# A change to a kernel

A Trainium2 kernel in raw Bass. Each change is traced through the code before it is run; then its result is given, and at the end why.

## The inputs

From the reference program:

~~~python
kernel_name = 'mk_seq_postln_d1_jaxref_r8_b17c87'
_drawn_inputs = setup_inputs
def setup_inputs(seed: int=0):
    np.random.seed(seed)
    _w = jnp.asarray
    def _L0_attn_setup():
        import jax, jax.numpy as jnp
        import numpy as np
        B, N, D = (8, 128, 512)
        H = 8
        HEAD_DIM = D // H
        E = HEAD_DIM // H
        key = jax.random.key(seed)
        ks = jax.random.split(key, 7)
        s = 0.02
        return {'x': jax.random.normal(ks[0], (B, N, D), dtype=jnp.float32), 'Wqk_w': jax.random.normal(ks[1], (2 * HEAD_DIM, D), dtype=jnp.float32) * s, 'Wqk_b': jnp.zeros((2 * HEAD_DIM,), dtype=jnp.float32), 'Wv_w': jax.random.normal(ks[2], (HEAD_DIM, D), dtype=jnp.float32) * s, 'Wv_b': jnp.zeros((HEAD_DIM,), dtype=jnp.float32), 'Wo_w': jax.random.normal(ks[3], (D, HEAD_DIM), dtype=jnp.float32) * s, 'Wo_b': jnp.zeros((D,), dtype=jnp.float32)}
    _L0_attn_in = _L0_attn_setup()
    def _L0_ffn_setup():
        import jax, jax.numpy as jnp
        import numpy as np
        H = 512
        I = 1792
        G = 128
        def dequant(q, s, g=G):
            O, In = q.shape
            return (q.reshape(O, In // g, g).astype(s.dtype) * s[:, :, None]).reshape(O, In)
        key = jax.random.key(seed)
        ks = jax.random.split(key, 7)
        x = jax.random.normal(ks[0], (2, 256, H), dtype=jnp.float32)
        def mk_qlinear(kq, ksc, out_d, in_d):
            q = jax.random.randint(kq, (out_d, in_d), -8, 8, dtype=jnp.int32)
            s = jax.random.uniform(ksc, (out_d, in_d // G), dtype=jnp.float32, minval=0.005, maxval=0.02)
            return (q, s)
        gate_q, gate_s = mk_qlinear(ks[1], ks[2], I, H)
        up_q, up_s = mk_qlinear(ks[3], ks[4], I, H)
        down_q, down_s = mk_qlinear(ks[5], ks[6], H, I)
        return {'x': x, 'gate_q': gate_q, 'gate_s': gate_s, 'up_q': up_q, 'up_s': up_s, 'down_q': down_q, 'down_s': down_s}
    _L0_ffn_in = _L0_ffn_setup()
    _d = {'L0_attn_x': _L0_attn_in['x'], 'L0_attn_Wqk_w': _L0_attn_in['Wqk_w'], 'L0_attn_Wqk_b': _L0_attn_in['Wqk_b'], 'L0_attn_Wv_w': _L0_attn_in['Wv_w'], 'L0_attn_Wv_b': _L0_attn_in['Wv_b'], 'L0_attn_Wo_w': _L0_attn_in['Wo_w'], 'L0_attn_Wo_b': _L0_attn_in['Wo_b'], 'L0_ffn_gate_q': _L0_ffn_in['gate_q'], 'L0_ffn_gate_s': _L0_ffn_in['gate_s'], 'L0_ffn_up_q': _L0_ffn_in['up_q'], 'L0_ffn_up_s': _L0_ffn_in['up_s'], 'L0_ffn_down_q': _L0_ffn_in['down_q'], 'L0_ffn_down_s': _L0_ffn_in['down_s']}
    _x0 = _d['L0_attn_x']
    _d['L0_attn_x'] = jax.random.normal(jax.random.fold_in(jax.random.key(seed), 1), (2, 1024, 512), dtype=_x0.dtype)
    del _x0
    return _d
def setup_inputs(seed=0):
    import zlib
    import numpy as np
    out = dict(_drawn_inputs(seed))
    spreads = {'L0_attn_Wqk_b': (0.0, 0.8), 'L0_attn_Wv_b': (0.0, 0.8), 'L0_attn_Wo_b': (0.0, 0.1)}
    factors = {'L0_attn_Wqk_w': 8.0, 'L0_attn_Wv_w': 8.0, 'L0_attn_Wo_w': 8.0}
    for name, (base, spread) in spreads.items():
        noise = np.random.default_rng([zlib.crc32(name.encode()), seed]).standard_normal(out[name].shape)
        drawn = base * np.exp(spread * noise) if base else spread * noise
        out[name] = jnp.asarray(drawn.astype(out[name].dtype))
    for name, factor in factors.items():
        out[name] = (out[name] * factor).astype(out[name].dtype)
    return out
~~~

## The kernel

This version passes the check below. Parts that the changes do not touch are left out, as marked.

~~~python
from contextlib import ExitStack
import numpy as np
import concourse.bass as bass
from concourse import mybir
ALU = mybir.AluOpType
ACT = mybir.ActivationFunctionType
F32 = mybir.dt.float32
F16 = mybir.dt.float16
BF16 = mybir.dt.bfloat16
AX = mybir.AxisListType
P = 128
B, N, D = 2, 1024, 512
T = B * N
H, E = 8, 8
HD = H * E
I = 1792
C = D // P
G = I // P
TB = 512
NB = T // TB
BT = TB // P
KT = N // P
SLOTS = 12
KR = SLOTS * E
MROW = 9 * E
VC = 32
HG = 4
NG = H // HG
STEPS = NG * KT
ALL = NB * STEPS
FG = HG * BT * 2
FIRST = NB * NG * FG
# ... lines 33 to 39 stand in the diff
    ctx = ExitStack()
    with ctx:
        def sb(name, shape, dt):
            return ctx.enter_context(nc.sbuf_tensor(name, shape, dt))
        def sem(name):
            return ctx.enter_context(nc.semaphore(name))
        stack = [sb(f"stack{b}", [P, 2, H * N], BF16) for b in range(B)]
# ... lines 47 to 53 stand in the diff
        vst = [arena[:, 2 + b, :].rearrange("p (k h v) -> p k h v", k=KT, h=H) for b in range(B)]
        x1t = [arena[:, k, :].bitcast(F16).rearrange("p (s c n) -> p s c n", s=2, c=C) for k in range(NB)]
        x1 = sb("x1", [P, T // P, D], F32)
        qkf = x1[:, 8:10, :].rearrange("p a n -> p (a n)")
        res1 = x1[:, 10:12, :].rearrange("p a n -> p (a n)")
        part = [x1[:, 12 + i, :].bitcast(BF16) for i in range(3)]
        vtmp = x1[:, 15, :]
# ... lines 61 to 81 stand in the diff
        avt = sb("avt", [P, 2, TB], F32)
        att = sb("att", [P, BT, KR], F32)
        attT = sb("attT", [KR, TB], F32)
        rec = sb("rec", [P, BT, HG], F32)
        mxh = sb("mxh", [P, 2, HG * BT, 2], F32)
        mx = sb("mx", [P, 2, HG * BT], F32)
        mres = sb("mres", [HG * BT, 2, P], F32)
        mp = sb("mp", [HG * BT, 2, 3, P], BF16)
        st = sb("st", [P, BT, 6], F32)
        mv = sb("mv", [P, BT, 2], F32)
        veps = sb("veps", [P, BT], F32)
# ... lines 93 to 99 stand in the diff
        s_bqk = sem("qk_bias_loaded")
        s_wv = sem("v_weights_loaded")
        s_wo = sem("out_weights_loaded")
        s_x = [sem(f"x_loaded{b}") for b in range(B)]
        s_gu = sem("gate_up_loaded")
        s_sc = sem("ffn_scales_loaded")
# ... lines 106 to 124 left out
        s_mld = [sem(f"max_rows_in_stack{g}") for g in range(NG)]
        s_scf = sem("scores_full")
        s_exp = sem("exp_done")
        s_av = sem("av_step_done")
        s_ave = sem("av_evacuated")
        s_rec = sem("denominators_inverted")
        s_bn = sem("ln_stats_of_tile")
        s_st = sem("ln_mean_variance_ready")
        s_ve = sem("ln_variance_plus_eps")
        s_rstd = sem("ln_inverse_ready")
# ... lines 135 to 152 stand in the diff
        s_out = sem("output_stored")
        block = ctx.enter_context(nc.Block())
        def ring_at(n):
            first = [("first", AHEAD + 4 * n + j, 0) for j in range(4) if AHEAD + 4 * n + j < FIRST]
            other = []
            f, r = divmod(n + 3, KT)
            if r == 0 and f < NB * NG:
                other.append(("M", f, 0))
            f, r = divmod(n - 9, KT)
# ... lines 162 to 164 left out
            if 0 <= u < NB - 1:
# ... lines 166 to 169 left out
                if r in X1T_AT:
                    other.append(("x1T", u, X1T_AT.index(r)))
            return first[0:2] + other + first[2:4]
        WO_AT, X1T_AT = (4, 6, 7, 8), (12, 13, 14, 15)
# ... lines 174 to 189 stand in the diff
            return "act" if use[0] in ("attT", "x1T") else "dve"
        read_counts = []
        for i, use in enumerate(ring_order):
            read_counts.append(1 + sum(reader(other) == reader(use) for other in ring_order[:i]))
        def wait_read(engine, *use):
            engine.wait_ge(s_rr[reader(use)], read_counts[ring_index[use]])
        def wait_ring_read(engine, end):
            for name in ("dve", "act"):
                engine.wait_ge(s_rr[name], sum(reader(use) == name for use in ring_order[:end]))
        def k_slot(engine, b, i, j, done):
            r = (3 * i + j) * E
            engine.dma_start(ks[b][r:r + E, :, :], part[j][HD:2 * HD, :]).then_inc(done, 16)
        def q_slot(engine, b, i, j, block, done):
# ... lines 203 to 228 stand in the diff
                for k in range(2):
                    if b == 0 and k == 0:
                        sp.dma_start(wqk_s[:], wqkT).then_inc(s_wqk, 16)
                    for c in range(C):
                        q0 = (2 * b + k) * TB
                        sp.dma_start(xt[k][:, c, :], xT[c, :, q0:q0 + TB]).then_inc(s_xt[k][c], 16)
# ... lines 235 to 254 left out
            def max_rows(f):
                u, g = divmod(f, NG)
                sp.wait_ge(s_mrow, f + 1)
                sp.wait_ge(s_rf, ring_count("first", (f + 1) * FG - 1, 0))
                b, k = divmod(u, N // TB)
                for i in range(3):
                    dst = qs[b][MROW + i:MROW + i + 1, k, g * HG:(g + 1) * HG, :]
                    sp.dma_start(dst, mp[:, f % 2, i, :]).then_inc(s_mld[g], 16)
            max_rows(0)
            sp.dma_start(gs_s[:], gs).then_inc(s_sc, 16)
            sp.dma_start(us_s[:], us).then_inc(s_sc, 16)
# ... lines 266 to 285 left out
        def _(pool):
# ... lines 287 to 297 left out
            def inverse(n, tiles=slice(0, BT)):
                pool.wait_ge(s_st, n + 1)
                nc.gpsimd.tensor_scalar(veps[:, tiles], mv[:, tiles, 1], EPS, None, ALU.add).then_inc(s_ve, 1)
                pool.wait_ge(s_ve, n + 1)
                nc.gpsimd.tensor_tensor(rstd[:, tiles], veps[:, tiles], mhalf[:, tiles], ALU.pow).then_inc(s_rstd, 1)
# ... lines 303 to 311 left out
            for c in range(C):
                pool.dma_start(wg[:, c, :], gq[c]).then_inc(s_gu, 16)
                pool.dma_start(wu[:, c, :], uq[c]).then_inc(s_gu, 16)
# ... lines 315 to 320 left out
            nc.gpsimd.tensor_tensor(res1, qkf, part[0], ALU.subtract).then_inc(s_split, 1)
# ... lines 322 to 324 left out
            nc.gpsimd.tensor_tensor(part[2], res1, part[1], ALU.subtract).then_inc(s_parts, 1)
# ... lines 326 to 332 left out
                    q_slot(pool, 1, i, j, 1, s_stq[1])
            def x1_low(u, c):
                pool.wait_ge(s_hi, u * C + c + 1)
# ... lines 336 to 343 stand in the diff
                    pool.wait_ge(s_scf, 2 * ALL // B)
# ... lines 345 to 385 stand in the diff
        def _(act):
            def project(b):
                for k in range(2):
# ... lines 389 to 391 left out
                    nc.scalar.activation(qkf[:, k * TB:(k + 1) * TB], bank[k], ACT.Identity, bias=bqk_s[:])\
# ... lines 393 to 398 left out
                nc.scalar.activation(vtmp, bank[2], ACT.Identity, bias=bv_s[:]).then_inc(s_projr, 1)
            def exps(n):
                for pair in range(2):
                    pi = 2 * n + pair
                    act.wait_ge(s_scf, pi + 1)
                    if n >= 2:
                        act.wait_ge(s_av, n - 1)
                    nc.scalar.activation(pbuf[:, pi % 4, :].rearrange("p (a n) -> p a n", a=2),
                                         ps[:, 2 * (pi % 2):2 * (pi % 2) + 2, :], ACT.Exp).then_inc(s_exp, 1)
            def av_out(f):
                act.wait_ge(s_av, (f + 1) * KT)
                if f >= 2:
                    act.wait_ge(s_rf, ring_count("avT", f - 2, 0))
                nc.scalar.activation(avt[:, f % 2, :], bank[AVB], ACT.Copy).then_inc(s_ave, 1)
            def x1_high(u, c):
                act.wait_ge(s_rf, ring_count("x1T", u, c))
                if u == 2:
                    act.wait_ge(s_av, 2 * STEPS)
                nc.scalar.activation(x1t[u][:, 0, c, :], ring_bank("x1T", u, c), ACT.Copy).then_inc(s_hi, 1)
                if u:
                    act.wait_ge(s_lo, C * (u - 1) + c + 1)
                nc.scalar.activation(x32[:, c, :], ring_bank("x1T", u, c), ACT.Copy).then_inc(s_rr["act"], 1)
            def att_out(u):
                act.wait_ge(s_rf, ring_count("attT", u, 0))
                nc.scalar.activation(attT[:], ring_bank("attT", u, 0)[0:KR, :], ACT.Copy).then_inc(s_rr["act"], 1)
            def ring_use(kind, u, k):
                if kind == "x1T":
                    x1_high(u, k)
                if kind == "attT":
                    att_out(u)
# ... lines 429 to 433 left out
            for n in range(ALL):
                exps(n)
                if n and n % KT == 0:
                    av_out(n // KT - 1)
# ... lines 438 to 492 stand in the diff
                def qk(k, c):
                    pe.wait_ge(s_xt[k][c], 16 * (b + 1))
                    if b and c == 0:
                        pe.wait_ge(s_projr, 3 * b)
                    mm = nc.tensor.matmul(bank[k], wqk_s[:, c, :], xt[k][:, c, :], start=(c == 0), stop=(c == C - 1))
                    if c == C - 1:
                        mm.then_inc(s_proj, 1)
                def v(c):
                    for k in range(2):
                        mm = nc.tensor.matmul(bank[2][k * HD:(k + 1) * HD, :], wv_s[:, c, :], xt[k][:, c, :],
                                              start=(c == 0), stop=(c == C - 1))
                    if c == C - 1:
                        mm.then_inc(s_proj, 1)
                def vt():
# ... lines 507 to 511 left out
                    for t in range(BT):
                        mm = nc.tensor.transpose(bank[3][:, t * P:(t + 1) * P], vtmp[:, t * P:(t + 1) * P], ident[:])
                    mm.then_inc(s_vt, 1)
                return [(qk, k, c) for k in range(2) for c in range(C)] + [(v, c) for c in range(C)] + [(vt,)]
            def first_pass(n):
                u, r = divmod(n, H * BT * 2)
                h, r = divmod(r, BT * 2)
                qt, half = divmod(r, 2)
                b, k = divmod(u, N // TB)
# ... lines 521 to 523 left out
                elif n % (4 * FG) == 0:
                    pe.wait_ge(s_stk[b], 16 * 18)
                elif n % (2 * FG) == 0:
                    pe.wait_ge(s_stq[b], 16 * 9)
                nc.tensor.matmul(ring_bank("first", n, 0), qs[b][:, k, h, qt * P:(qt + 1) * P],
# ... lines 529 to 538 stand in the diff
                    return
                if kind == "M":
                    pe.wait_ge(s_mxc, u + 1)
                    mm = nc.tensor.transpose(dst[0:HG * BT, 0:P], mx[:, u % 2, :], ident[:])
                elif kind == "avT":
                    pe.wait_ge(s_ave, u + 1)
                    for t in range(BT):
                        mm = nc.tensor.transpose(dst[:, t * P:(t + 1) * P], avt[:, u % 2, t * P:(t + 1) * P], ident[:])
                elif kind == "attT":
                    wait_read(pe, "avT", NG * u + 1, 0)
                    for t in range(BT):
                        mm = nc.tensor.transpose(dst[0:KR, t * P:(t + 1) * P], att[:, t, :], ident[:])
                elif kind == "wo":
                    if k == 0:
                        pe.wait_ge(s_wo, 16)
# ... lines 554 to 560 stand in the diff
                mm.then_inc(s_rf, 1)
            def scores(n, pair):
                u, s = divmod(n, STEPS)
                g, kt = divmod(s, KT)
                b, k = divmod(u, N // TB)
# ... lines 566 to 572 left out
                for j in range(2):
                    h = g * HG + 2 * pair + j
                    mm = nc.tensor.matmul(bank[2 * (pi % 2) + j], ks[b][:, h, kt * P:(kt + 1) * P],
                                          qs[b][:, k, h, :], start=True, stop=True)
                mm.then_inc(s_scf, 1)
            def av(n):
# ... lines 579 to 584 left out
                if kt == 0 and n:
                    pe.wait_ge(s_ave, n // KT)
                for j in range(HG):
                    mm = nc.tensor.matmul(bank[AVB][j * VC:(j + 1) * VC, :], vst[b][:, kt, g * HG + j, :],
                                          pbuf[:, (2 * n + j // 2) % 4, (j % 2) * TB:(j % 2 + 1) * TB],
                                          start=(kt == 0), stop=(kt == KT - 1))
                mm.then_inc(s_av, 1)
# ... lines 592 to 603 left out
            for n in range(ALL):
                uses = ring_at(n)
                late = max(1, len(uses) - (2 if len(uses) >= 4 else 0))
                scores(n, 0)
                for use in uses[0:1]:
                    ring_use(*use)
                scores(n, 1)
                for use in uses[1:late + 1]:
                    ring_use(*use)
                if n:
                    av(n - 1)
# ... lines 615 to 675 stand in the diff
            nc.vector.memset(att[:], 0.0).then_inc(s_zero, 1)
            nc.vector.memset(arena[:, 2:4, :], 0.0).then_inc(s_zero, 1)
# ... lines 678 to 681 left out
            def split(k):
                cols = slice(k * TB, (k + 1) * TB)
# ... lines 684 to 693 left out
            def place_v(b):
                dve.wait_ge(s_vt, b + 1)
                for k in range(2):
                    src = bank[3].rearrange("p (t k h e) -> p t k h e", t=BT, k=2, h=H)[:, :, k, :, :]
                    nc.vector.tensor_copy(vst[b][:, k * BT:(k + 1) * BT, :, 0:E], src).then_inc(s_vc, 1)
            def reduce(n):
                f, r = divmod(n, HG * BT * 2)
                qh, half = divmod(r, 2)
                dve.wait_ge(s_rf, ring_count("first", n, 0))
                nc.vector.tensor_reduce(mxh[:, f % 2, qh, half:half + 1], ring_bank("first", n, 0), AX.X, ALU.max)\
                  .then_inc(s_rr["dve"], 1)
            def combine(f):
                wait_read(dve, "first", (f + 1) * FG - 1, 0)
# ... lines 707 to 710 left out
            def split_max(f):
                dve.wait_ge(s_rf, ring_count("M", f, 0))
                if f >= 2:
                    dve.wait_ge(s_mld[f % NG], 16 * 3 * (f // NG))
# ... lines 715 to 717 left out
                nc.vector.tensor_tensor(mres[:, 0, :], rows, mp[:, f % 2, 0, :], ALU.subtract).then_inc(s_rr["dve"], 1)
# ... lines 719 to 725 left out
            def normalise(f):
                dve.wait_ge(s_rf, ring_count("avT", f, 0))
                g = f % NG
                src = ring_bank("avT", f, 0).rearrange("p (t h v) -> p t h v", t=BT, h=HG)
                nc.vector.reciprocal(rec[:], src[:, :, :, E]).then_inc(s_rec, 1)
                dve.wait_ge(s_rec, f + 1)
                dst = att[:, :, g * HG * E:(g + 1) * HG * E].rearrange("p t (h e) -> p t h e", h=HG)
                nc.vector.tensor_tensor(dst, src[:, :, :, 0:E], rec[:].unsqueeze(3).to_broadcast([P, BT, HG, E]),
                                        ALU.mult).then_inc(s_rr["dve"], 1)
            def add_attention(u, t):
                dve.wait_ge(s_rf, ring_count("wo", u, t))
                if t == 0:
                    dve.wait_ge(s_x[u * TB // N], 16)
                x1_t = x1[:, u * BT + t, :]
                nc.vector.tensor_tensor(x1_t, ring_bank("wo", u, t), x1_t, ALU.add).then_inc(s_rr["dve"], 1)
                wait_read(dve, "wo", u, t)
# ... lines 742 to 760 stand in the diff
            def ring_use(kind, u, k):
                if kind == "first":
                    reduce(u)
                    if (u + 1) % FG == 0:
                        combine(u // FG)
                elif kind == "M":
                    split_max(u)
                elif kind == "avT":
                    normalise(u)
                elif kind == "wo":
                    add_attention(u, k)
            for n, use in enumerate(before):
                ring_use(*use)
                if n == AHEAD - 2:
                    place_v(1)
            for n in range(ALL):
                for use in ring_at(n):
# ... lines 778 to 841 stand in the diff
                x1_t = x1[:, (NB - 1) * BT + k, :]
                dve.wait_ge(s_rstd, 2 * NB + k)
                nc.vector.tensor_scalar(x1_t, x1_t, mv[:, k, 0:1], rstd[:, k:k + 1], ALU.subtract, ALU.mult)\
                  .then_inc(s_res, 1)
def kernel(L0_attn_x, L0_attn_Wqk_w, L0_attn_Wqk_b, L0_attn_Wv_w, L0_attn_Wv_b, L0_attn_Wo_w, L0_attn_Wo_b,
# ... lines 847 to 874 left out
    args = [nc.dram_tensor(name, a.shape, mybir.dt.from_np(a.dtype), kind="ExternalInput").ap()
# ... lines 876 to 880 left out
~~~

## The check

Each version is built for the chip and then run in the instruction-level simulator with its race detector on. The run must end, and the outputs must be finite and agree with the reference within bounds. A version can fail by a data race, a semaphore race, a deadlock, NaN or inf, wrong values, a read of memory that it has not written, or a refusal by the build. The simulator fills memory that was never written with NaN and refuses most reads of bytes that still belong to an earlier tile. The race detector takes semaphore waits and drains, with what follows from them, as order. Queue order serves between TensorE's matmuls and transposes, except in the row-tile case below; on another engine it does not order a compute instruction's write after an earlier compute instruction's read, whatever the distance. It also counts as data races, when nothing orders them, two engines on one PSUM bank and 32-partition quadrant, reads included; two matmuls from different row tiles of one tiling mode into one bank and quadrant; and two Pool instructions in which different Q7 cores both read or both write the same 16 partitions, the cores being counted from each operand's start partition. A wait on an engine's compute instruction covers its earlier compute instructions. Most reads of SBUF or PSUM bytes last written under another tensor's name are refused, padding included.

## Change 1, to the kernel above

~~~diff
--- before.py
+++ after.py
@@ -33,7 +33,9 @@
 AHEAD = FG + 14
 TILES = NB * G
 LAG = 3
-NM = LAG + 2
+NM = 6
+HELD = 6
+TINY = 2.0 ** -62
 EPS = 1e-5
 MINUS_ONES = float(np.array([0xBF80BF80], np.uint32).view(np.float32)[0])
 def build(nc, x, xT, wqkT, bqk, wvT, bv, woT, gq, gs, uq, us, dq, ds, out):
@@ -47,7 +49,7 @@
         ks = [stack[b][0:KR, 0, :].rearrange("p (h n) -> p h n", h=H) for b in range(B)]
         qs = [stack[b][0:KR, 1, :].rearrange("p (k h n) -> p k h n", k=N // TB, h=H) for b in range(B)]
         wd = stack[0][:, 0, 0:G * D].bitcast(F16).rearrange("p (g n) -> p g n", g=G)
-        yacc = stack[0][:, 1, :].bitcast(F32).rearrange("p (b c n) -> p b c n", b=2, c=C)
+        y = stack[0][:, 1, :].bitcast(F32).rearrange("p (b c n) -> p b c n", b=2, c=C)
         mparts = stack[1][:, 0, 0:2 * NM * TB].bitcast(F16).rearrange("p (s k n) -> p s k n", s=2, k=NM)
         arena = sb("arena", [P, NB, C * TB], F32)
         xt = [arena[:, k, :].rearrange("p (c n) -> p c n", c=C) for k in range(2)]
@@ -61,21 +63,20 @@
         wg = sb("wg", [P, C, I], F16)
         wu = sb("wu", [P, C, I], F16)
         pbuf = sb("pbuf", [P, 4, 2 * TB], F32)
-        tmp = pbuf[:, :, :].rearrange("p a (b n) -> p (a b) n", b=2)
-        ag, au, sg = [tmp[:, 0 + k, :] for k in range(2)], [tmp[:, 2 + k, :] for k in range(2)], \
-            [tmp[:, 4 + k, :] for k in range(2)]
-        b1 = sb("b1", [P, 2, TB], F32)
-        bg, bu = [tmp[:, 6, :], b1[:, 0, :]], [tmp[:, 7, :], b1[:, 1, :]]
-        yscaled = sb("yscaled", [P, 2, TB], F32)
+        sg = [pbuf[:, 0, k * TB:(k + 1) * TB] for k in range(2)]
         x32 = sb("x32", [P, C, D], F32)
         wqk_s = sb("wqk_s", [P, C, 2 * HD], F32)
         wv_s = sb("wv_s", [P, C, HD], F32)
         wo_s = sb("wo_s", [KR, D], F32)
         bqk_s = sb("bqk_s", [P, 1], F32)
         bv_s = sb("bv_s", [P, 1], F32)
-        gs_s = sb("gs_s", [P, G, C], F32)
-        us_s = sb("us_s", [P, G, C], F32)
-        ds_s = sb("ds_s", [P, C, G], F32)
+        scales = sb("scales", [P, 3 * G * C], F32)
+        gs_s, us_s = [scales[:, k * G * C:(k + 1) * G * C].rearrange("p (g c) -> p g c", g=G) for k in range(2)]
+        ds_s = scales[:, 2 * G * C:].rearrange("p (c g) -> p c g", c=C)
+        small = sb("small", [P, 3 * G * C], F32)
+        ratio = sb("ratio", [P, 3 * G * C], F32)
+        gr, ur = [ratio[:, k * G * C:(k + 1) * G * C].rearrange("p (g c) -> p g c", g=G) for k in range(2)]
+        dr = ratio[:, 2 * G * C:].rearrange("p (c g) -> p c g", c=C)
         ident = sb("ident", [P, P], F32)
         mhalf = sb("mhalf", [P, BT], F32)
         warm = sb("warm", [P, 1], F32)
@@ -93,7 +94,8 @@
         rstd = sb("rstd", [P, BT], F32)
         ps = ctx.enter_context(nc.psum_tensor("ps", [P, 8, TB], F32))
         bank = [ps[:, k, :] for k in range(8)]
-        AVB, GUB = 6, 4
+        AVB = 6
+        gbank, ubank = (bank[4], bank[7]), (bank[5], bank[6])
         RING = (4, 5, 7)
         s_xt = [[sem(f"xt_loaded{k}_{c}") for c in range(C)] for k in range(2)]
         s_wqk = sem("qk_weights_loaded")
@@ -135,18 +137,16 @@
         s_x1 = sem("x1_ready")
         s_hi = sem("x1t_high_ready")
         s_lo = sem("x1t_low_ready")
-        s_guf = sem("gate_up_full")
-        s_a0 = sem("even_group_scaled")
-        s_gud = sem("odd_group_added")
-        s_gsum = sem("gate_summed")
-        s_usum = sem("up_summed")
-        s_silu = sem("silu_done")
-        s_mul = sem("inner_ready")
+        s_raw = sem("scales_guarded")
+        s_ratio = sem("scale_ratios_ready")
+        s_gf = [sem(f"gate_group_full{k}") for k in range(2)]
+        s_gs = [sem(f"gate_group_scaled{k}") for k in range(2)]
+        s_uf = [sem(f"up_group_full{k}") for k in range(2)]
+        s_us = [sem(f"up_group_scaled{k}") for k in range(2)]
         s_mh = sem("inner_high_ready")
         s_ml = sem("inner_low_ready")
-        s_df = sem("down_full")
-        s_dr = {"dve": sem("down_read_by_dve"), "act": sem("down_read_by_act")}
-        s_ya = sem("down_added_by_pool")
+        s_df = [sem(f"down_group_full{c}") for c in range(C)]
+        s_dr = [sem(f"down_group_scaled{c}") for c in range(C)]
         s_tf = sem("results_turned")
         s_tr = sem("results_added")
         s_res = sem("result_ready")
@@ -174,16 +174,14 @@
         before = [("first", n, 0) for n in range(AHEAD)]
         before.insert(FG + 5, ("M", 0, 0))
         tail = [("avT", NB * NG - 1, 0), ("attT", NB - 1, 0)] + [("wo", NB - 1, k) for k in range(BT)] \
-            + [None, None] + [use for c in range(C) for use in (("x1T", NB - 1, c), None)]
-        def tail_at(t):
-            return [tail[t]] if 0 <= t < len(tail) and tail[t] else []
+            + [("x1T", NB - 1, c) for c in range(C)]
         ring_order = before + [use for n in range(ALL) for use in ring_at(n)]
         BEFORE_TAIL = len(ring_order)
-        ring_order = ring_order + [use for use in tail if use]
+        ring_order = ring_order + tail
         ring_index = {use: i for i, use in enumerate(ring_order)}
         def ring_bank(*use):
             i = ring_index[use]
-            return bank[RING[i % 3] if i < BEFORE_TAIL else 0]
+            return bank[RING[i % 3] if i < BEFORE_TAIL else (i - BEFORE_TAIL) % C]
         def ring_count(*use):
             return ring_index[use] + 1
         def reader(use):
@@ -203,26 +201,27 @@
             r = (3 * i + j) * E
             engine.dma_start(qs[b][r:r + E, block, :, :], part[i][0:HD, block * TB:(block + 1) * TB])\
                   .then_inc(done, 16)
-        def down_reader(t, c):
-            return "act" if c == 3 or (c == 2 and t % G < 4) or (c == 1 and t % G == 0) else "dve"
-        downs = [(t, c) for t in range(TILES) for c in range(C)]
-        down_counts, counted = {}, {"dve": 0, "act": 0, "pool": 0}
-        for t, c in downs:
-            counted[down_reader(t, c)] += 1
-            down_counts[t, c] = counted[down_reader(t, c)]
-            if down_reader(t, c) == "act" and t % G:
-                counted["pool"] += 1
-                down_counts[t, c, "pool"] = counted["pool"]
-        def wait_down_read(engine, t, c):
-            engine.wait_ge(s_dr[down_reader(t, c)], down_counts[t, c])
-        def wait_down_added(engine, t, c):
-            if (t, c, "pool") in down_counts:
-                engine.wait_ge(s_ya, down_counts[t, c, "pool"])
-            else:
-                wait_down_read(engine, t, c)
-        def turn_at(t):
-            blk, i = divmod(t, G)
-            return (blk - 1, i - LAG) if 1 <= blk < NB and LAG <= i < LAG + BT else None
+        def slots_of_periods():
+            slots, turns, t = {}, {}, 0
+            ring = {0: [[tail[0]], [], [tail[1]], []], 1: [[use] for use in tail[2:6]], 5: [[use] for use in tail[6:]]}
+            for p in range(2 * TILES):
+                slots[p] = [[("ring", *use) for use in uses] for uses in ring.get(p, [[]] * C)]
+                if p < HELD or len(turns) == NB:
+                    continue
+                if t and t % G == 0 and t // G - 1 not in turns:
+                    blk = t // G - 1
+                    turns[blk] = p
+                    slots[p] = [[], [("turn", blk, 0)], [("turn", blk, 1)], [("turn", blk, 2), ("turn", blk, 3)]]
+                elif t < TILES and t + LAG <= p:
+                    two = t + LAG < p and t % G < G - 1
+                    downs = [("down", t + k, c) for k in range(1 + two) for c in range(C)]
+                    slots[p] = [downs[k * (1 + two):(k + 1) * (1 + two)] for k in range(C)]
+                    t += 1 + two
+            return slots, turns
+        slots, turns = slots_of_periods()
+        PERIODS = max(p for p in slots if any(slots[p])) + 1
+        def down_by_act(c):
+            return c < C - 1
         @block.sync
         def _(sp):
             def load_xt(b):
@@ -336,8 +335,15 @@
                 wait_read(pool, "x1T", u, c)
                 nc.gpsimd.tensor_tensor(x1t[u][:, 1, c, :], x32[:, c, :], x1t[u][:, 0, c, :], ALU.subtract)\
                   .then_inc(s_lo, 1)
+            def apply(n, done):
+                pool.wait_ge(s_rstd, n + 1)
+                for t in range(BT):
+                    x1_t = x1[:, (n % NB) * BT + t, :]
+                    nc.gpsimd.tensor_scalar(x1_t, x1_t, mv[:, t, 0:1], rstd[:, t:t + 1], ALU.subtract, ALU.mult)\
+                      .then_inc(done, 1)
             for u in range(NB - 1):
                 inverse(u)
+                apply(u, s_x1)
                 for c in range(C):
                     x1_low(u, c)
                 if u == 0:
@@ -345,41 +351,27 @@
                     for g in range(0, G, G // 2):
                         pool.dma_start(wd[:, g:g + G // 2, :], dq[g:g + G // 2].rearrange("g p n -> p g n"))\
                             .then_inc(s_dq, 16)
-            def inner_low(t):
+            def inner_parts(t):
+                pool.wait_ge(s_us[t % 2], C * (t // 2 + 1))
+                if t >= NM:
+                    pool.wait_ge(s_df[C - 1], t - NM + 1)
+                nc.gpsimd.tensor_copy(mparts[:, 0, t % NM, :], sg[t % 2]).then_inc(s_mh, 1)
                 pool.wait_ge(s_mh, t + 1)
-                if t:
-                    pool.wait_ge(s_ml, t)
-                if t >= NM:
-                    pool.wait_ge(s_df, C * (t - NM + 1))
-                nc.gpsimd.tensor_tensor(mparts[:, 1, t % NM, :], sg[t % 2], mparts[:, 0, t % NM, :],
-                                        ALU.subtract).then_inc(s_ml, 1)
-            def sums(t):
-                for acc, half, summed, done in ((ag, bg, s_gsum, 3), (au, bu, s_usum, 4)):
-                    pool.wait_ge(s_gud, 4 * t + done)
-                    nc.gpsimd.tensor_tensor(acc[t % 2], acc[t % 2], half[t % 2], ALU.add).then_inc(summed, 1)
-            def add_down(t):
+                nc.gpsimd.tensor_tensor(mparts[:, 1, t % NM, :], sg[t % 2], mparts[:, 0, t % NM, :], ALU.subtract)\
+                  .then_inc(s_ml, 1)
+            for p in range(PERIODS):
+                if 2 <= p < TILES + 2:
+                    inner_parts(p - 2)
+                if p == 3:
+                    inverse(NB - 1)
+                    apply(NB - 1, s_x1)
                 for c in range(C):
-                    if (t, c, "pool") in down_counts:
-                        wait_down_read(pool, t, c)
-                        wait_down_added(pool, t - 1, c)
-                        y = yacc[:, (t // G) % 2, c, :]
-                        nc.gpsimd.tensor_tensor(y, yscaled[:, down_counts[t, c, "pool"] % 2, :], y, ALU.add)\
-                            .then_inc(s_ya, 1)
-            for t in range(TILES + LAG + 1):
-                blk, i = divmod(t, G)
-                if t == 7:
-                    inverse(NB - 1)
-                if t > LAG:
-                    add_down(t - LAG - 1)
-                if 1 <= t <= TILES:
-                    inner_low(t - 1)
-                if t < TILES:
-                    sums(t)
-                for use in tail_at(t - 1):
-                    if use[0] == "x1T":
-                        x1_low(*use[1:])
-                if 1 <= blk < NB and i == G - 1:
-                    inverse(NB + blk - 1)
+                    if ("ring", "x1T", NB - 1, c) in slots[p][c]:
+                        x1_low(NB - 1, c)
+                for blk in range(NB - 1):
+                    if p == turns[blk] + 3:
+                        inverse(NB + blk)
+                        apply(NB + blk, s_res)
             for k in range(BT):
                 inverse(2 * NB - 1 + k, slice(k, k + 1))
         @block.scalar
@@ -438,55 +430,47 @@
                 for use in ring_at(n):
                     ring_use(*use)
             av_out(NB * NG - 1)
+            act.wait_ge(s_ratio, 2)
+            act.wait_ge(s_av, ALL)
+            def scale_gate(t, c):
+                act.wait_ge(s_gf[t % 2], C * (t // 2) + c + 1)
+                nc.scalar.activation(gbank[t % 2], gbank[t % 2], ACT.Copy, scale=gr[:, t % G, c:c + 1])\
+                  .then_inc(s_gs[t % 2], 1)
             def silu(t):
-                act.wait_ge(s_gsum, t + 1)
+                act.wait_ge(s_gf[t % 2], C * (t // 2 + 1))
                 if t >= 2:
                     act.wait_ge(s_ml, t - 1)
-                nc.scalar.activation(sg[t % 2], ag[t % 2], ACT.Silu).then_inc(s_silu, 1)
-            def inner_high(t):
-                act.wait_ge(s_mul, t + 1)
-                if t >= NM:
-                    act.wait_ge(s_df, C * (t - NM + 1))
-                nc.scalar.activation(mparts[:, 0, t % NM, :], sg[t % 2], ACT.Copy).then_inc(s_mh, 1)
-            def down_out(t):
+                nc.scalar.activation(sg[t % 2], gbank[t % 2], ACT.Silu, scale=gs_s[:, t % G, C - 1:C])\
+                  .then_inc(s_gs[t % 2], 1)
+            def down_out(t, c):
                 blk, i = divmod(t, G)
-                for c in range(C):
-                    if down_reader(t, c) != "act":
-                        continue
-                    act.wait_ge(s_df, C * t + c + 1)
-                    if i == 0:
-                        dst = yacc[:, blk % 2, c, :]
-                        if blk >= 2:
-                            act.wait_ge(s_tf, BT * (blk - 1))
-                    else:
-                        n = down_counts[t, c, "pool"]
-                        dst = yscaled[:, n % 2, :]
-                        if n > 2:
-                            act.wait_ge(s_ya, n - 2)
-                    nc.scalar.activation(dst, bank[c], ACT.Copy, scale=ds_s[:, c, i:i + 1]).then_inc(s_dr["act"], 1)
-            act.wait_ge(s_sc, 48)
-            act.wait_ge(s_av, ALL)
-            def scale_group(t, c):
-                i = t % G
-                for n, (dst, scl) in enumerate((((ag, bg)[c // 2], gs_s), ((au, bu)[c // 2], us_s))):
-                    act.wait_ge(s_guf, 8 * t + 2 * c + n + 1)
-                    if t >= 2:
-                        act.wait_ge(((s_silu, s_mul), (s_gsum, s_usum))[c // 2][n], t - 1)
-                    nc.scalar.activation(dst[t % 2], bank[GUB + n], ACT.Copy, scale=scl[:, i, c:c + 1])\
-                      .then_inc(s_a0, 1)
-            for t in range(TILES + LAG):
-                if t < TILES:
-                    scale_group(t, 0)
-                for use in tail_at(t - 1):
-                    ring_use(*use)
-                if 1 <= t <= TILES:
-                    silu(t - 1)
-                if t < TILES:
-                    scale_group(t, 2)
-                if 1 <= t <= TILES:
-                    inner_high(t - 1)
-                if t >= LAG:
-                    down_out(t - LAG)
+                act.wait_ge(s_df[c], t + 1)
+                if i < G - 1:
+                    dst, scl = bank[c], dr[:, c, i:i + 1]
+                else:
+                    dst, scl = y[:, blk % 2, c, :], ds_s[:, c, i:i + 1]
+                    if blk >= 2:
+                        act.wait_ge(s_tf, BT * (blk - 1))
+                nc.scalar.activation(dst, bank[c], ACT.Copy, scale=scl).then_inc(s_dr[c], 1)
+            def slot(p, k):
+                for what, *args in slots[p][k]:
+                    if what == "ring":
+                        ring_use(*args)
+                    if what == "down" and down_by_act(args[1]):
+                        down_out(*args)
+            for p in range(PERIODS):
+                if p < TILES:
+                    scale_gate(p, 0)
+                if 1 <= p <= TILES:
+                    scale_gate(p - 1, 2)
+                slot(p, 0)
+                slot(p, 1)
+                if p < TILES:
+                    scale_gate(p, 1)
+                if 1 <= p <= TILES:
+                    silu(p - 1)
+                slot(p, 2)
+                slot(p, 3)
         @block.tensor
         def _(pe):
             def projections(b):
@@ -529,10 +513,12 @@
                                  ks[b][:, h, half * TB:(half + 1) * TB], start=True, stop=True).then_inc(s_rf, 1)
             def ring_use(kind, u, k):
                 i = ring_index[kind, u, k]
-                if i >= 3:
-                    wait_read(pe, *ring_order[i - (3 if i < BEFORE_TAIL else 1)])
+                if 3 <= i < BEFORE_TAIL:
+                    wait_read(pe, *ring_order[i - 3])
                 if (kind, u, k) == tail[0]:
                     pe.wait_ge(s_exp, 2 * ALL)
+                if i >= BEFORE_TAIL + C:
+                    wait_read(pe, *ring_order[i - C])
                 dst = ring_bank(kind, u, k)
                 if kind == "first":
                     first_pass(u)
@@ -554,7 +540,7 @@
                         wait_read(pe, "attT", u, 0)
                     mm = nc.tensor.matmul(dst, attT[:, k * P:(k + 1) * P], wo_s[:], start=True, stop=True)
                 else:
-                    pe.wait_ge(s_x1, u + 1)
+                    pe.wait_ge(s_x1, BT * (u + 1))
                     for t in range(BT):
                         mm = nc.tensor.transpose(dst[:, t * P:(t + 1) * P], x1[:, u * BT + t, k * P:(k + 1) * P],
                                                  ident[:])
@@ -615,61 +601,66 @@
                 for use in uses[late + 1:]:
                     ring_use(*use)
             av(ALL - 1)
+            def gate(t, c):
+                blk, i = divmod(t, G)
+                if t >= 2 or c:
+                    pe.wait_ge(s_gs[t % 2], C * (t // 2) + c)
+                for a in range(2):
+                    mm = nc.tensor.matmul(gbank[t % 2], wg[:, c, i * P:(i + 1) * P], x1t[blk][:, a, c, :],
+                                          start=(c == 0 and a == 0), stop=(a == 1), skip_group_check=True)
+                mm.then_inc(s_gf[t % 2], 1)
+            def up(t, c):
+                blk, i = divmod(t, G)
+                if t >= 2 or c:
+                    pe.wait_ge(s_us[t % 2], C * (t // 2) + c)
+                elif t == 1:
+                    pe.wait_ge(s_ave, NB * NG)
+                for a in range(2):
+                    mm = nc.tensor.matmul(ubank[t % 2], wu[:, c, i * P:(i + 1) * P], x1t[blk][:, a, c, :],
+                                          start=(c == 0 and a == 0), stop=(a == 1), skip_group_check=True)
+                mm.then_inc(s_uf[t % 2], 1)
             def down(t, c):
-                i = t % G
+                blk, i = divmod(t, G)
                 if c == 0:
                     pe.wait_ge(s_ml, t + 1)
                 if t == 0 and c == 0:
                     pe.wait_ge(s_dq, 32)
+                    wait_ring_read(pe, len(ring_order))
                 if t:
-                    wait_down_read(pe, t - 1, c)
-                if c == 0:
-                    for use in tail_at(t + LAG - 1):
-                        wait_read(pe, *use)
-                    if turn_at(t + LAG - 1):
-                        blk, k = turn_at(t + LAG - 1)
-                        pe.wait_ge(s_tr, BT * blk + k + 1)
+                    pe.wait_ge(s_dr[c], t)
+                if i == 0 and blk:
+                    pe.wait_ge(s_tr, BT * (blk - 1) + c + 1)
                 for a in range(2):
                     mm = nc.tensor.matmul(bank[c], wd[:, i, c * P:(c + 1) * P], mparts[:, a, t % NM, :],
-                                          start=(a == 0), stop=(a == 1))
-                mm.then_inc(s_df, 1)
-            def turn(blk, k, dst):
+                                          start=(i == 0 and a == 0), stop=(a == 1), skip_group_check=True)
+                mm.then_inc(s_df[c], 1)
+            def turn(blk, k):
                 for c in range(C):
-                    wait_down_added(pe, blk * G + G - 1, c)
-                    y = yacc[:, blk % 2, c, k * P:(k + 1) * P]
-                    mm = nc.tensor.transpose(dst[:, c * P:(c + 1) * P], y, ident[:])
+                    if k == 0:
+                        pe.wait_ge(s_dr[c], G * (blk + 1))
+                    mm = nc.tensor.transpose(bank[k][:, c * P:(c + 1) * P], y[:, blk % 2, c, k * P:(k + 1) * P],
+                                             ident[:])
                 mm.then_inc(s_tf, 1)
+            def slot(p, k):
+                for what, *args in slots[p][k]:
+                    if what == "ring":
+                        ring_use(*args)
+                    elif what == "down":
+                        down(*args)
+                    else:
+                        turn(*args)
             pe.wait_ge(s_gu, 16 * 2 * C)
             wait_ring_read(pe, BEFORE_TAIL)
-            for t in range(TILES + LAG):
-                blk, i = divmod(t, G)
-                if t < TILES and i == 0:
-                    pe.wait_ge(s_hi, C * (blk + 1))
-                    pe.wait_ge(s_lo, C * (blk + 1))
-                for j in range(8):
-                    if t < TILES:
-                        c, n = divmod(j, 2)
-                        w = (wg, wu)[n]
-                        if j >= 4 or t:
-                            pe.wait_ge((s_a0, s_gud)[c % 2], 4 * t + 2 * (c // 2) + n - 1)
-                        elif j == AVB - GUB:
-                            pe.wait_ge(s_ave, NB * NG)
-                        for a in range(2):
-                            mm = nc.tensor.matmul(bank[GUB + j % 4], w[:, c, i * P:(i + 1) * P], x1t[blk][:, a, c, :],
-                                                  start=(a == 0), stop=(a == 1))
-                        mm.then_inc(s_guf, 1)
-                    if t >= LAG and j in (3, 7):
-                        down(t - LAG, j // 2 - 1)
-                        down(t - LAG, j // 2)
-                if t >= LAG and (tail_at(t) or turn_at(t)):
-                    wait_down_read(pe, t - LAG, 0)
-                for use in tail_at(t):
-                    ring_use(*use)
-                if turn_at(t):
-                    turn(*turn_at(t), bank[0])
-            for k in range(BT):
-                wait_down_read(pe, TILES - 1, k)
-                turn(NB - 1, k, bank[k])
+            for p in range(PERIODS):
+                if p < TILES and p % G == 0:
+                    pe.wait_ge(s_hi, C * (p // G + 1))
+                    pe.wait_ge(s_lo, C * (p // G + 1))
+                for k, (group, c) in enumerate(((gate, 0), (up, 0), (gate, 1), (up, 1))):
+                    if p < TILES:
+                        group(p, c)
+                    if 1 <= p <= TILES:
+                        group(p - 1, c + 2)
+                    slot(p, k)
         @block.vector
         def _(dve):
             nc.vector.memset(mhalf[:], -0.5).then_inc(s_const, 1)
@@ -742,19 +733,28 @@
                 nc.vector.bn_stats(st[:, t, :], x1_t).then_inc(s_bn, 1)
             def mean_variance(n):
                 dve.wait_ge(s_bn, BT * (n + 1))
+                if n > NB:
+                    dve.wait_ge(s_res, BT * (n - NB))
+                elif n:
+                    dve.wait_ge(s_x1, BT * n)
                 for t in range(BT):
                     op = nc.vector.bn_aggr(mv[:, t, :], st[:, t, :])
                 op.then_inc(s_st, 1)
-            def apply(n, done, tiles=range(BT)):
-                blk = n % NB
-                dve.wait_ge(s_rstd, n + 1)
-                for t in tiles:
-                    x1_t = x1[:, blk * BT + t, :]
-                    op = nc.vector.tensor_scalar(x1_t, x1_t, mv[:, t, 0:1], rstd[:, t:t + 1], ALU.subtract, ALU.mult)
-                    if done is s_res:
-                        op.then_inc(s_res, 1)
-                if done is not s_res and t == BT - 1:
-                    op.then_inc(done, 1)
+            def scale_ratios():
+                dve.wait_ge(s_sc, 48)
+                nc.vector.tensor_tensor(small[:], scales[:], scales[:], ALU.mult).then_inc(s_raw, 1)
+                dve.wait_ge(s_raw, 1)
+                nc.vector.tensor_scalar(small[:], small[:], TINY * TINY / 4, TINY, ALU.is_lt, ALU.mult).then_inc(s_raw, 1)
+                dve.wait_ge(s_raw, 2)
+                nc.vector.tensor_tensor(scales[:], small[:], scales[:], ALU.add).then_inc(s_raw, 1)
+                dve.wait_ge(s_raw, 3)
+                nc.vector.reciprocal(small[:], scales[:]).then_inc(s_raw, 1)
+                dve.wait_ge(s_raw, 4)
+                for first, last, n in ((0, 2 * G * C, C), (2 * G * C, 3 * G * C, G)):
+                    own, after, to = [tile[:, first:last].rearrange("p (a n) -> p a n", n=n)
+                                      for tile in (scales, small, ratio)]
+                    nc.vector.tensor_tensor(to[:, :, 0:n - 1], own[:, :, 0:n - 1], after[:, :, 1:n], ALU.mult)\
+                      .then_inc(s_ratio, 1)
             split(0)
             split(1)
             place_v(0)
@@ -778,64 +778,71 @@
                     ring_use(*use)
                 if n > STEPS and n % STEPS == 8:
                     mean_variance(n // STEPS - 1)
-                if n > STEPS and n % STEPS in (9, 10, 11):
-                    apply(n // STEPS - 1, s_x1, ([0], [1], [2, 3])[n % STEPS - 9])
+                if n == STEPS:
+                    scale_ratios()
+            def scale_up(t, c):
+                dve.wait_ge(s_uf[t % 2], C * (t // 2) + c + 1)
+                if t == 0 and c == 0:
+                    dve.wait_ge(s_ratio, 2)
+                nc.vector.tensor_scalar(ubank[t % 2], ubank[t % 2], ur[:, t % G, c:c + 1], None, ALU.mult)\
+                  .then_inc(s_us[t % 2], 1)
             def product(t):
-                dve.wait_ge(s_silu, t + 1)
-                dve.wait_ge(s_usum, t + 1)
-                nc.vector.tensor_tensor(sg[t % 2], sg[t % 2], au[t % 2], ALU.mult).then_inc(s_mul, 1)
+                dve.wait_ge(s_uf[t % 2], C * (t // 2 + 1))
+                dve.wait_ge(s_gs[t % 2], C * (t // 2 + 1))
+                nc.vector.scalar_tensor_tensor(out=sg[t % 2], in0=ubank[t % 2], scalar=us_s[:, t % G, C - 1:C],
+                                               in1=sg[t % 2], op0=ALU.mult, op1=ALU.mult).then_inc(s_us[t % 2], 1)
             def down_out(t, c):
-                if down_reader(t, c) != "dve":
-                    return
                 blk, i = divmod(t, G)
-                dve.wait_ge(s_df, C * t + c + 1)
-                y, scl = yacc[:, blk % 2, c, :], ds_s[:, c, i:i + 1]
-                if t == 0:
-                    dve.wait_ge(s_sc, 48)
-                if i == 0:
+                dve.wait_ge(s_df[c], t + 1)
+                if i < G - 1:
+                    dst, scl = bank[c], dr[:, c, i:i + 1]
+                else:
+                    dst, scl = y[:, blk % 2, c, :], ds_s[:, c, i:i + 1]
                     if blk >= 2:
                         dve.wait_ge(s_tf, BT * (blk - 1))
-                    op = nc.vector.tensor_scalar(y, bank[c], scl, None, ALU.mult)
-                else:
-                    wait_down_added(dve, t - 1, c)
-                    op = nc.vector.scalar_tensor_tensor(out=y, in0=bank[c], scalar=scl, in1=y,
-                                                        op0=ALU.mult, op1=ALU.add)
-                op.then_inc(s_dr["dve"], 1)
-            def add_result(blk, k, src):
+                nc.vector.tensor_scalar(dst, bank[c], scl, None, ALU.mult).then_inc(s_dr[c], 1)
+            def add_result(blk, k):
                 n = BT * blk + k
                 dve.wait_ge(s_tf, n + 1)
-                nc.vector.tensor_tensor(x1[:, n, :], src, x1[:, n, :], ALU.add).then_inc(s_tr, 1)
+                nc.vector.tensor_tensor(x1[:, n, :], bank[k], x1[:, n, :], ALU.add).then_inc(s_tr, 1)
+            def result_stats(blk, k):
+                n = BT * blk + k
                 dve.wait_ge(s_tr, n + 1)
                 nc.vector.bn_stats(st[:, k, :], x1[:, n, :]).then_inc(s_bn, 1)
-            for t in range(TILES + LAG):
-                blk, i = divmod(t, G)
-                for use in tail_at(t - 1):
-                    ring_use(*use)
-                if t and turn_at(t - 1):
-                    add_result(*turn_at(t - 1), bank[0])
-                for c in (1, 3):
-                    for n, (acc, scl) in enumerate((((ag, bg)[c // 2], gs_s), ((au, bu)[c // 2], us_s))):
-                        if t < TILES:
-                            dve.wait_ge(s_guf, 8 * t + 2 * c + n + 1)
-                            dve.wait_ge(s_a0, 4 * t + c + n)
-                            nc.vector.scalar_tensor_tensor(out=acc[t % 2], in0=bank[GUB + 2 + n],
-                                                           scalar=scl[:, i, c:c + 1], in1=acc[t % 2],
-                                                           op0=ALU.mult, op1=ALU.add).then_inc(s_gud, 1)
-                    if t >= LAG:
-                        down_out(t - LAG, c - 1)
-                        down_out(t - LAG, c)
-                    if c == (3 if t == TILES else 1) and 1 <= t <= TILES:
-                        product(t - 1)
-                if t == 6:
+            def slot(p, k):
+                for what, *args in slots[p][k]:
+                    if what == "ring":
+                        ring_use(*args)
+                    elif what == "down" and not down_by_act(args[1]):
+                        down_out(*args)
+                    elif what == "turn" and args[0] < NB - 1:
+                        add_result(*args)
+            for p in range(PERIODS):
+                slot(p, 0)
+                if p < TILES:
+                    scale_up(p, 0)
+                if 1 <= p <= TILES:
+                    scale_up(p - 1, 2)
+                slot(p, 1)
+                if p == 2:
                     mean_variance(NB - 1)
-                if t == 7:
-                    apply(NB - 1, s_x1)
-                if 1 <= blk < NB and i == LAG + BT:
-                    mean_variance(NB + blk - 1)
-                if blk >= 2 and i < 2:
-                    apply(NB + blk - 2, s_res, range(2 * i, 2 * i + 2))
+                for blk in range(NB - 1):
+                    if p in (turns[blk] + 1, turns[blk] + 2):
+                        for k in range(2):
+                            result_stats(blk, 2 * (p - turns[blk] - 1) + k)
+                    if p == turns[blk] + 2:
+                        mean_variance(NB + blk)
+                slot(p, 2)
+                if p < TILES:
+                    scale_up(p, 1)
+                if 1 <= p <= TILES:
+                    product(p - 1)
+                slot(p, 3)
             for k in range(BT):
-                add_result(NB - 1, k, bank[k])
+                add_result(NB - 1, k)
+                result_stats(NB - 1, k)
+                if k == 0:
+                    dve.wait_ge(s_res, BT * (NB - 1))
                 dve.wait_ge(s_bn, BT * (2 * NB - 1) + k + 1)
                 nc.vector.bn_aggr(mv[:, k, :], st[:, k, :]).then_inc(s_st, 1)
             for k in range(BT):
~~~

### Trace

1. The hunks in order.
- Constants: `NM = 6`, `HELD`, `TINY`.
- `yacc` becomes `y`, over the same bytes.
- `ag/au/bg/bu`, `b1` and `yscaled` go, and `sg` is in `pbuf` slot 0. `scales`, `small` and `ratio` are new, each 3*14*4 F32.
- Banks: gate 4/7, up 5/6, down 0..3. Semaphores become per bank parity or per column.
- The tail ring uses banks 0..3, and `slots_of_periods` builds a schedule.
- Pool takes over `apply` and both inner parts.
- ACT takes gate scaling, silu and down c<3. PE gets `gate/up/down/turn`, with groups left open across engine writes.
- DVE gets `scale_ratios`, up scaling, `product`, down c=3 and the results.

2. Space: `b1` and `yscaled` free 8192 bytes per partition. Scales were 672, and the three new tensors are 2016. The total shrinks. `mparts` takes 2*6*512 = 6144 of the 8192 elements in its half of `stack[1]`.

3. Ratios. Gate runs c=0..3 in one bank, and after group c<3 the bank is multiplied by `gr[..c]` = s[c]/s[c+1]. Silu multiplies by s[3]. The telescoped result is the sum of s[c]*part[c]. For `dr`, n=G over "(c g)" gives s[c,i]/s[c,i+1], and the last group uses `ds_s`. The last ratio column is never written; is it read? `gr/ur` are read only at c in 0..2 and `dr` only at i < 13, so no. The guard threshold TINY²/4 = 2^-126, and the drawn scales are at least 0.005, so they are unchanged. Each in-place step waits on `s_raw`; readers wait `s_ratio` 2.

4. Does an accumulation survive an engine's rewrite of PSUM? `start=(c == 0 and a == 0)` clears the bank's bits once, and the first matmul sets them on all 512 columns. The Trainium skill's PSUM page states that VectorE and ScalarE writes leave the bits alone, and that a later matmul without the flag adds to engine-written data where the bit is set. Groups 1..3 therefore add to the scaled sum. Each bank holds only one open group. The outputs are fp32, legal for both engines.

5. Gate handshake. `gate(0,0)` is free after `wait_ring_read(pe, BEFORE_TAIL)`. `gate(0,1)` waits `s_gs[0]` 1, `gate(0,3)` waits 3, and silu makes 4. `gate(2,0)` waits 4. Up is identical with `s_us`, product being the fourth increment. `up(1,0)` enters bank 6 after `s_ave` 8, the last `av_out`. The last trip t=55 has counts 108..112 on both sides. PE never shares these banks with a running reader.

6. Schedule by hand. p=0..5 hold ring uses only.
- p=6: downs 0,1. p=7: 2,3. p=8: 4,5. p=9: 6, then t=p-3 up to 13 at p=16.
- p=17 turns block 0; p=18 has downs 14,15; then single again. The other turns are 31, 45 and 59.
- `PERIODS` is 60, and all 56 downs appear.

7. Can the six `mparts` slots block? `inner_parts(6)` at Pool p=8 waits `s_df[3]` 1, from PE p=6, which needs `s_ml` 1. PE p=6 also needs silu(4), hence `s_ml` 3, Pool p=4. In steady state down(t-6) is issued at t-3, before Pool p=t+2. No cycle there. The low and high writes both follow the last down reader, since TensorE completes matmuls in order.

8. Double downs: p=6 slot 0 holds (0,0),(0,1), slot 1 (0,2),(0,3), slot 2 (1,0),(1,1). (1,0) waits `s_dr[0]` 1, which ACT gives in its slot 0 after `scale_gate(6,0)` and `scale_gate(5,2)`. PE issued both before its slot 0. DVE serves (0,3) in slot 1 after `scale_up(6,0)` and `(5,2)`, both already issued by PE. (1,3) is in slot 3 after `product(5)`, whose `up(5,3)` precedes PE's slot 3. No engine waits on something behind itself.

9. Tail ring: avT bank 0, attT 1, wo 2,3,0,1, x1T 2,3,0,1. The first waits `s_exp` 2*ALL, which frees banks 0..3 of scores. From the fifth on, `ring_order[i - C]` is the previous user of that bank. `down(0,0)` waits for all ring reads.

10. Tail timing: wo at p=1, `mean_variance(3)` on DVE p=2, Pool `apply(3)` at p=3, x1T at p=5 waiting `s_x1` 16. Pool p=3 needs product(1), from DVE p=2. `x1_low(3,c)` at p=5 follows ACT's own p=5. Block 3 is read at p=42. `sg` overlays `pbuf`, and ACT waited `s_av` ALL.

11. `apply` moved, so DVE no longer waits `s_rstd` before rewriting `st` and `mv`. For `mv`, `mean_variance` waits `s_x1` BT*n, or `s_res` BT*(n-4): n=4 gives 16, n=5 gives 4. `rstd` is rewritten by Pool after `s_st` n+1, itself behind that wait.

12. Is `st` rewritten while an old `bn_aggr` still reads? In the main loop the `bn_aggr` increments `s_st`, Pool applies, PE waits `s_x1` for x1T, and the next wo's `s_rf` brings this to DVE. At p=18 the same holds through `s_x1` 16 and PE. At p=32 it goes through Pool's p=20 `s_st` wait, then `s_ml`, PE and `s_uf`. Ordered each time.

13. Results: `turn(blk,0)` waits every `s_dr[c]` for 14*(blk+1), so `y` is written and banks are drained. `down(14,c)` waits `s_tr` c+1. `y` is reused at blk≥2 after `s_tf` 4*(blk-1). `s_res` gets 12 from Pool, and DVE waits for 12 before its own increments, so the two incrementers do not mix. Final `s_rstd` is 7+k+1 = 8+k on both sides.

14. `scale_ratios` at n=16 waits `s_sc` 48. The load of `ds` stands in left-out lines; if it sat late behind DVE work this would stall, but nothing printed shows that. The store loop is also left out, and `s_res` still counts one per tile.

15. The riskiest access is the matmul adding into a bank that ACT or DVE has rewritten. `pe.wait_ge(s_gs[t % 2], C * (t // 2) + c)` and its `s_us`/`s_dr` twins close it, together with the bits staying set. No fault is found on the printed lines, so a pass is expected, with the unseen `ds` load as residual doubt.

Verdict before the run: it passes the check (chance of passing: 84 in 100).

### Result

The version passed the check. It also gave the right result on a Trainium2 chip.

## Why change 1 passed

A near version deadlocked:

~~~text
DeadlockException: Deadlock detected!
simulate(): machine quiescent with 14 timeline(s) still parked — deadlock:
  Core 0: DVE is stuck at I-7135 (BNStats, kernel.py:811): results_added (Sem173) is 12 and must be >= 13. Everything found on this core that adds to it has run; DVE I-6995 (TensorTensor, kernel.py:807) is the last in program order.
  Core 0: SP is stuck at I-157 (DMACopy, kernel.py:282): result_ready (Sem174) is 12 and must be >= 13. DVE I-7152 (TensorScalarPtr, kernel.py:850) wou
~~~

From that version to this one:

~~~diff
--- before.py
+++ after.py
@@ -207,5 +207,5 @@
             for p in range(2 * TILES):
                 slots[p] = [[("ring", *use) for use in uses] for uses in ring.get(p, [[]] * C)]
-                if p < HELD or t == TILES:
+                if p < HELD or len(turns) == NB:
                     continue
                 if t and t % G == 0 and t // G - 1 not in turns:
@@ -213,11 +213,11 @@
                     turns[blk] = p
                     slots[p] = [[], [("turn", blk, 0)], [("turn", blk, 1)], [("turn", blk, 2), ("turn", blk, 3)]]
-                elif t + LAG <= p:
+                elif t < TILES and t + LAG <= p:
                     two = t + LAG < p and t % G < G - 1
                     downs = [("down", t + k, c) for k in range(1 + two) for c in range(C)]
                     slots[p] = [downs[k * (1 + two):(k + 1) * (1 + two)] for k in range(C)]
                     t += 1 + two
-            return slots, turns, p
-        slots, turns, _ = slots_of_periods()
+            return slots, turns
+        slots, turns = slots_of_periods()
         PERIODS = max(p for p in slots if any(slots[p])) + 1
         def down_by_act(c):
@@ -816,5 +816,5 @@
                     elif what == "down" and not down_by_act(args[1]):
                         down_out(*args)
-                    elif what == "turn":
+                    elif what == "turn" and args[0] < NB - 1:
                         add_result(*args)
             for p in range(PERIODS):
@@ -840,4 +840,5 @@
                 slot(p, 3)
             for k in range(BT):
+                add_result(NB - 1, k)
                 result_stats(NB - 1, k)
                 if k == 0:
~~~

The easiest place to break is the end of the down schedule. The near version skipped a period once `t == TILES`. Down 55 falls in period 58 and brings `t` to 56, so the turn of block 3, due in period 59, was never made. `turns` held only 17, 31 and 45, so only 4*3 = 12 results were turned and added. Its final loop still ran `result_stats(NB - 1, k)`, whose `dve.wait_ge(s_tr, n + 1)` asks for 13. The message agrees: `results_added` is 12 and must be >= 13, at a DVE BNStats, with no adder left. SP stands behind it: `result_ready` is 12, the Pool's three blocks, and the 13th comes from a later DVE instruction.

The passing version continues until `len(turns) == NB`, so period 59 turns block 3. The slot guard `args[0] < NB - 1` leaves its additions to `add_result(NB - 1, k)` in the final loop, once each.

The other risk is adding in a bank that an engine rescaled. `s_gs`, `s_us` and `s_dr` order the accesses; the Trainium skill's PSUM page says such writes leave the accumulate bits alone. The deadlock rule comes from the message and the code's counts.

The trace in hindsight. Steps 6 and 13 decide the end of the schedule: turns at 17, 31, 45 and 59, `PERIODS` 60, and the final `s_rstd` of 8+k on both sides all recount. Step 4 settles the accumulation. The trace never followed `s_tr` from 12 to 16 through `add_result(NB - 1, k)`, the very count on which the near version stopped, so that risk was closed only in part. Step 14 rested on left-out lines for the `ds` load and the stores; the simulator pass settles that `s_sc` reaches 48 and that the stores end. The chip run gave the right result.

To carry over. When a generated schedule replaces explicit loops, run the generator past its last input item and check that the final flush (here the last block's turn and its four additions) is emitted exactly once.
